# A change to a kernel

A Trainium2 kernel in raw Bass. Each change is traced through the code before it is run; then its result is given, and at the end why.

## The inputs

From the reference program:

~~~python
kernel_name = 'mk_flamingo_gated_d2_seqx_r4_0a4cf0'
~~~

The reference program's inputs, by name, type and shape:

~~~text
x: float32 [2, 1024, 256]
ctx_1024: float32 [2, 77, 256]
mask_BxS2_bf0: bool [2, 77]
g_xattn: float32 [2]
g_ffn: float32 [2]
L0_xattn_Wq: float32 [256, 256]
L0_xattn_bq: float32 [256]
L0_xattn_Wk: float32 [256, 256]
L0_xattn_bk: float32 [256]
L0_xattn_Wv: float32 [256, 256]
L0_xattn_bv: float32 [256]
L0_ffn_w_gate: float32 [768, 256]
L0_ffn_w_up: float32 [768, 256]
L0_ffn_w_down: float32 [256, 768]
L1_xattn_Wq: float32 [256, 256]
L1_xattn_bq: float32 [256]
L1_xattn_Wk: float32 [256, 256]
L1_xattn_bk: float32 [256]
L1_xattn_Wv: float32 [256, 256]
L1_xattn_bv: float32 [256]
L1_xattn_Wo: float32 [256, 256]
L1_xattn_bo: float32 [256]
L1_xattn_logit_scale: float32 [16]
L1_xattn_bias_table: float32 [257, 16]
L1_ffn_w_red: float32 [256, 16]
L1_ffn_wg: float32 [8, 16]
L1_ffn_W1: float32 [8, 256, 512]
L1_ffn_b1: float32 [8, 512]
L1_ffn_W2: float32 [8, 512, 256]
L1_ffn_b2: float32 [8, 256]
~~~

## The kernel

This version passes the check below. Parts that the changes do not touch are left out, as marked.

~~~python
import numpy as np
import concourse.bass as bass
from concourse import mybir
from contextlib import ExitStack
F32 = mybir.dt.float32
BF16 = mybir.dt.bfloat16
I16 = mybir.dt.int16
U16 = mybir.dt.uint16
I32 = mybir.dt.int32
U8 = mybir.dt.uint8
ALU = mybir.AluOpType
ACT = mybir.ActivationFunctionType
AX = mybir.AxisListType
ds = bass.ds
P = 128
NB, S, D = 2, 1024, 256
NT = NB * S // P
TB = S // P
KEYS = 77
CH = D // P
H, HD = 16, 16
HK = H * KEYS
HQ = 4
HQK = HQ * KEYS
NQ = H // HQ
VE = HD + 1
F = 768
FJ = F // P
BLK = 32
QB = 512
NQB = NB * S // QB
E, HID, G = 8, 512, 16
HJ = HID // P
NS = NT + E - 1
MAXD = 128
NEAR = 2
EXT = NEAR * P + KEYS - 1
ROW = D + 4
NMR, RSTD, COEF, IDC = D, D + 1, D + 2, D + 3
EPS = 1e-5
MAGIC = 1.5 * 2.0 ** 23
QMAX = 32767.0
TINY = 1e-12
NEG = -(2.0 ** 126)
NOWHERE = 1 << 20
class Signals:
    def __init__(self, sem):
# ... lines 48 to 60 left out
        self.consts = sem("consts")
# ... lines 62 to 142 left out
        self.mv_c = sem("mv_c")
        self.rstd_c = sem("rstd_c")
# ... lines 145 to 147 left out
        self.near_sb = sem("near_sb")
# ... lines 149 to 161 left out
        self.x3_done = sem("x3_done")
        self.mv_d = sem("mv_d")
        self.rstd_d = sem("rstd_d")
        self.y_d = sem("y_d")
        self.y4T_ps = sem("y4T_ps")
        self.y4T_sb = sem("y4T_sb")
        self.lg_ps = sem("lg_ps")
        self.lg_sb = sem("lg_sb")
        self.lx_sb = sem("lx_sb")
        self.ex_sb = sem("ex_sb")
        self.oh_sb = sem("oh_sb")
        self.cnt_ps = sem("cnt_ps")
        self.pos_sb = sem("pos_sb")
        self.scattered = sem("scattered")
        self.rows_in0 = sem("rows_in0")
        self.rows_in1 = sem("rows_in1")
        self.ys_sb = sem("ys_sb")
        self.ysT_ps = sem("ysT_ps")
        self.ysT_sb = sem("ysT_sb")
        self.h_ps = sem("h_ps")
        self.hb_sb = sem("hb_sb")
        self.gelu_sb = sem("gelu_sb")
        self.hT_ps = sem("hT_ps")
        self.hT_sb = sem("hT_sb")
        self.eo_ps = sem("eo_ps")
        self.res_sb = sem("res_sb")
        self.rows_out0 = sem("rows_out0")
        self.rows_out1 = sem("rows_out1")
        self.dve_step = sem("dve_step")
        self.act_step = sem("act_step")
        self.pool_step = sem("pool_step")
        self.dve_past = sem("dve_past")
        self.pool_past = sem("pool_past")
class Chain:
    def __init__(self, eng, sem):
        self.eng, self.sem, self.base, self.n = eng, sem, 0, 0
    def mark(self, ins):
        self.n += 1
        ins.then_inc(self.sem, 1)
        return self.base + self.n
    def link(self, ins):
        self.eng.wait_ge(self.sem, self.mark(ins))
    def enter(self, i, per):
        self.done, self.per = self.base + self.n, per
        self.base, self.n = self.done + i * per, 0
    def leave(self, times):
        assert self.n == self.per, (self.n, self.per)
        self.base, self.n = self.done + times * self.per, 0
def flamingo_kernel(nc, a, out):
    ctx = ExitStack()
    with ctx:
        def sb(name, shape, dt=F32):
            return ctx.enter_context(nc.sbuf_tensor(name, shape, dt))
        def sem(name):
            return ctx.enter_context(nc.semaphore(name))
        bank = [ctx.enter_context(nc.psum_tensor(f"bank{i}", [P, 512], F32)) for i in range(8)]
        pb = [b[:, :] for b in bank]
        rows_d = nc.dram_tensor("sorted_rows", [NS * P, ROW], F32).ap()
        ext_d = nc.dram_tensor("bias_by_distance", [H, EXT], F32).ap()
        X = sb("x_rows", [P, NT, ROW])
        XI = X[:, :, :].bitcast(I32)
        YT = sb("yT", [P, CH, NB * S])
        BIGG = sb("big_g", [P, FJ * NB * S])
        BIGU = sb("big_u", [P, FJ * NB * S])
        TMP = sb("tmp", [P, 6144])
        FW = sb("ffn_w", [P, 4608])
        GT = BIGG[:, :].rearrange("p (j n) -> p j n", j=FJ)
        UT_ = BIGU[:, :].rearrange("p (j n) -> p j n", j=FJ)
        def part(reg, off, shape, dt=F32):
            n = int(np.prod(shape[1:]))
            words = n if dt in (F32, I32) else n // 2
            v = reg[0:shape[0], off:off + words]
            if dt != F32:
                v = v.bitcast(dt)
            if len(shape) == 3:
                v = v.rearrange("p (a b) -> p a b", a=shape[1])
            if len(shape) == 4:
                v = v.rearrange("p (a b c) -> p a b c", a=shape[1], b=shape[2])
            return v
        ident = sb("ident", [P, P])
# ... lines 242 to 244 left out
        before = sb("before", [P, P], BF16)
        headof = sb("headof", [P, 8])
        expand = part(BIGU, 10880, [H, D])
        mhalf = sb("mhalf", [P, 4])
        half = sb("half", [E, 1])
        ids = sb("ids", [P, NT], I32)
        slot_i = part(BIGG, 4608, [P, NS, E - 1], I32)
        slot = sb("slot", [P, NS, E - 1])
        rank_i = part(BIGG, 4800, [P, E], I32)
# ... lines 254 to 256 left out
        CTX = part(BIGU, 8192, [KEYS, NB, D])
# ... lines 258 to 263 left out
        CTXT = part(BIGU, 8960, [P, CH, NB * KEYS])
# ... lines 265 to 274 left out
        stat = sb("stat", [P, 4, 6])
        mv = sb("mv", [P, 4, 2])
        ve = sb("ve", [P, 4])
        rstd = sb("rstd", [P, 4])
# ... lines 279 to 281 left out
        WN = part(BIGG, 0, [P, 18 * 8, BLK])
        WUT = part(FW, 0, [P, CH, F])
        WGT = part(FW, CH * F, [P, CH, F])
        WDT = part(FW, 2 * CH * F, [P, FJ, D])
# ... lines 286 to 294 left out
        HF = 3 * QB
# ... lines 296 to 316 left out
        KBD = sb("k_blockdiag", [P, NB * CH * 8, KEYS])
# ... lines 318 to 320 left out
        CM = sb("const_rows", [4, NB, HK], BF16)
# ... lines 322 to 326 left out
        BN = part(TMP, 1024, [P, NEAR * 3, HK], BF16)
# ... lines 328 to 335 left out
        WR = part(BIGU, 11136, [P, CH, G])
        WRT = part(BIGU, 11168, [G, D])
# ... lines 338 to 341 left out
        WGNT = sb("wgnT", [G, E])
        GM = sb("gm", [P, CH, E])
        W1 = part(BIGG, 0, [P, E * CH, HID])
        W2 = part(BIGU, 0, [P, E * HJ, D])
        B1 = part(FW, 0, [P, E * HID])
        B2 = part(TMP, 0, [P, E * D])
        y4 = part(BIGG, 8192, [P, 4, D])
        y4T = part(BIGG, 9216, [P, 4, D])
        LG = part(BIGU, 8192, [P, NT, E])
        LX = part(BIGU, 8320, [P, NT, E])
        LM = sb("lm", [P, NT])
        OH = part(BIGU, 8448, [P, NT, E])
        OHB = sb("onehotb", [P, NT, E], BF16)
        TOT = part(BIGU, 8576, [P, NT, E])
        CUM = part(BIGU, 8704, [P, NT + 1, E])
# ... lines 357 to 359 left out
        start128 = sb("start128", [P, E])
        pos_i = sb("pos_i", [P, NT], I32)
        rid = sb("row_ids", [P, 2], I32)
        eslot = sb("eslot", [P, NS])
        ob = part(BIGG, 8704, [P, 2, D])
        EXPS = sb("exp_of_slot", [P, NS], I32)
        YW = YT[:, :, :].rearrange("p a b -> p (a b)")
        rb = part(YW, 0, [P, 2, ROW])
        ys = part(YW, 520, [P, 2, D])
        ysT = part(YW, 1032, [P, 2, D])
        hb = part(YW, 1544, [P, 2, HID])
        hT = part(YW, 2568, [P, 2, HID])
        res = part(BIGG, 8192, [P, 2, D])
        pad = part(BIGG, 4864, [P, ROW])
        s = Signals(sem)
        block = ctx.enter_context(nc.Block())
        @block.sync
        def _(sp):
            def chunks(w):
                return w.rearrange("(c p) n -> p c n", p=P)
            def column(v):
                return v.rearrange("(c p) -> p c", p=P)
            def row(v):
                return v.rearrange("(a n) -> a n", a=1)
# ... lines 384 to 437 left out
            sp.dma_start(W2.rearrange("p (e c) h -> p e c h", e=E),
                         a["L1_ffn_W2"].rearrange("e (c p) h -> p e c h", p=P)).then_inc(s.ld_w2, 16)
            sp.dma_start(B1, row(a["L1_ffn_b1"].rearrange("e h -> (e h)")).to_broadcast([P, E * HID])).then_inc(s.ld_b1, 16)
            sp.wait_ge(s.x3_done, NT)
            sp.dma_start(B2, row(a["L1_ffn_b2"].rearrange("e h -> (e h)")).to_broadcast([P, E * D])).then_inc(s.ld_b2, 16)
            sp.wait_ge(s.scattered, 16 * NT)
            def rows_in(u, t, after):
                if after is not None:
                    sp.wait_ge(s.res_sb, after)
                sp.dma_start(rb[:, u, :], rows_d[ds(t * P, P), :]).then_inc(s.rows_in0 if u == 0 else s.rows_in1, 16)
            rows_in(0, 0, None)
            rows_in(1, 1, None)
            with sp.Fori(1, NS // 2) as i:
                rows_in(0, 2 * i, 2 * i - 1)
                rows_in(1, 2 * i + 1, 2 * i)
            rows_in(0, NS - 1, NS - 2)
        @block.gpsimd
        def _(pool):
            c = Chain(pool, s.pool_step)
# ... lines 457 to 462 left out
            c.link(pool.affine_select(out=flipb[:, :], in_=flipb[:, :], compare_op=ALU.not_equal, fill=1.0,
                                      base=-(P - 1), pattern=[[1, P]], channel_multiplier=1))
            pool.memset(half[:, :], 0.5)
            pool.memset(mhalf[:, :], -0.5).then_inc(s.consts, 1)
            c.link(pool.affine_select(out=headof[:, :], in_=ones[:, 0:8], compare_op=ALU.is_ge, fill=0.0,
                                      base=0, pattern=[[-HD, 8]], channel_multiplier=1))
            c.link(pool.affine_select(out=headof[:, :], in_=headof[:, :], compare_op=ALU.is_ge, fill=0.0,
# ... lines 470 to 485 left out
            def rstds(t, mv_ready, done, per):
                pool.wait_ge(mv_ready, t + 4)
                pool.sem_inc(s.pool_past, 1)
                c.link(pool.tensor_scalar(ve[:, :], mv[:, :, 1], EPS, None, ALU.add))
                pool.tensor_tensor(rstd[:, :], ve[:, :], mhalf[:, :], ALU.pow).then_inc(done, 1)
            with pool.Fori(0, NT // 4) as i:
                c.enter(i, 2)
                rstds(4 * i, s.mv_a, s.rstd_a, 2)
                rstds(4 * i, s.mv_b, s.rstd_b, 2)
            c.leave(NT // 4)
            pool.wait_ge(s.ld_l1, 16 * 14)
            pool.tensor_scalar(keep, keep8[:, :], -1.0, 1.0, ALU.mult, ALU.add).then_inc(s.keep_sb, 1)
            c.link(pool.tensor_scalar(mrow, mrow8[:, :], NEG, None, ALU.mult))
            mrow3 = mrow.rearrange("p (b k) -> p b k", b=NB)
# ... lines 500 to 523 left out
            def all_max(k, ready, done):
                pool.wait_ge(ready, 1)
                pool.partition_all_reduce(sc[:, k + 1:k + 2], sc[:, k:k + 1], P,
                                          bass.bass_isa.ReduceOp.max).then_inc(done, 1)
            all_max(0, s.ax_sb, s.ar_x)
            all_max(2, s.am_g, s.ar_g)
            all_max(4, s.am_z, s.ar_z)
            all_max(6, s.am_u, s.ar_u)
            all_max(8, s.am_p, s.ar_p)
            for n in range(NEAR):
                pool.wait_ge(s.ld_near, 16 * (n + 1))
                for k in range(3):
                    ins = pool.tensor_copy(BN[:, 3 * n + k, :], bstage)
                    if k < 2:
                        c.link(ins)
                        c.link(pool.tensor_tensor(bstage, bstage, BN[:, 3 * n + k, :], ALU.subtract))
                ins.then_inc(s.near_sb, 1)
            with pool.Fori(0, NT // 4) as i:
                c.enter(i, 1)
                rstds(4 * i, s.mv_c, s.rstd_c, 1)
            c.leave(NT // 4)
            with pool.Fori(0, NT // 4) as i:
                c.enter(i, 1)
                rstds(4 * i, s.mv_d, s.rstd_d, 1)
            c.leave(NT // 4)
            pool.wait_ge(s.pads_written, 16)
            pool.wait_ge(s.pos_sb, 1)
            for t in range(NT):
                pool.indirect_dma_start(rows_d, bass.IndirectOffsetOnAxis(pos_i[:, t:t + 1], 0),
                                        X[:, t, :], None).then_inc(s.scattered, 16)
            def rows_out(u, t):
                pool.wait_ge(s.res_sb, t + 1)
                pool.sem_inc(s.pool_past, 1)
                pool.indirect_dma_start(out.rearrange("b s d -> (b s) d"),
                                        bass.IndirectOffsetOnAxis(rid[:, u:u + 1], 0),
                                        res[:, u, :], None, bounds_check=NB * S - 1,
                                        oob_is_err=False).then_inc(s.rows_out0 if u == 0 else s.rows_out1, 16)
            with pool.Fori(0, NS // 2) as i:
                rows_out(0, 2 * i)
# ... lines 563 to 567 left out
        def _(act):
            c = Chain(act, s.act_step)
            def copy(out_, in_, ready, n, done, **k):
                act.wait_ge(ready, n)
                act.activation(out_, in_, ACT.Copy, **k).then_inc(done, 1)
            act.wait_ge(s.ld_l0, 16 * 9)
            act.activation(tg[:, :], gates[:, :], ACT.Tanh).then_inc(s.tg_sb, 1)
            act.wait_ge(s.tg_sb, 1)
            copy(CTXT, pb[0][:, 0:2 * NB * KEYS].rearrange("p (c n) -> p c n", c=CH), s.ctxT_ps, 1, s.ctxT_sb)
# ... lines 577 to 607 left out
            with act.Fori(0, NQB) as q:
                for j in range(FJ):
                    copy(GT[:, j, ds(q * QB, QB)], pb[j], s.gu_ps, FJ * q + j + 1, s.gu_sb)
            act.wait_ge(s.scal_g, 1)
            with act.Fori(0, NQB) as q:
                c.enter(q, 2)
                for h in range(2):
# ... lines 615 to 631 left out
            def ints(q):
                copy(UT_[:, :, ds(q * QB, QB)], GT[:, :, ds(q * QB, QB)], s.tq_p, q + 1, s.no_done, bias=-MAGIC)
# ... lines 634 to 644 left out
            def pair(t):
                for u in range(2):
                    for ci in range(CH):
                        act.wait_ge(s.q_ps, t + u + 1)
                        ins = act.activation(qT[:, u, ci * P:(ci + 1) * P], pb[u][:, ci * P:(ci + 1) * P], ACT.Identity,
                                             bias=bq1[:, ci:ci + 1])
                    ins.then_inc(s.q_sb, 1)
                for k in range(2 * NQ + 2):
                    if k < 2 * NQ:
                        e4 = e_[:, k // NQ, (k % NQ) * HQK:(k % NQ + 1) * HQK]
                        act.wait_ge(s.e_sub, NQ * t + k + 1)
                        act.activation(e4, e4, ACT.Exp).then_inc(s.e_exp, 1)
                    if k >= 2:
                        m = k - 2
                        copy(pT[:, m // NQ, (m % NQ) * 512:(m % NQ + 1) * 512], pb[6 + m % 2][0:KEYS, :],
                             s.pT_ps, NQ * t + m + 1, s.pT_sb)
                        if m == NQ + 1:
                            copy(attT[:, 0, :], pb[0][:, 0:D], s.attT_ps, t + 1, s.attT_sb)
                copy(attT[:, 1, :], pb[1][:, 0:D], s.attT_ps, t + 2, s.attT_sb)
            for b in range(NB):
                pair(b * TB)
                with act.Fori(0, (TB - NEAR) // 2) as i:
                    pair(b * TB + NEAR + 2 * i)
            with act.Fori(0, NT // 4) as i:
                for u in range(4):
                    copy(y4T[:, u, :], pb[u][:, 0:D], s.y4T_ps, 4 * i + u + 1, s.y4T_sb)
            act.wait_ge(s.lx_sb, 1)
            act.activation(LX, LX, ACT.Exp).then_inc(s.ex_sb, 1)
            def expert(u, t, rows):
                act.wait_ge(s.rows_in0 if u == 0 else s.rows_in1, rows)
                act.activation(ys[:, u, :], rb[:, u, 0:D], ACT.Identity, scale=rb[:, u, RSTD:RSTD + 1],
                               bias=rb[:, u, NMR:NMR + 1]).then_inc(s.ys_sb, 1)
            def transposed(u, t):
                copy(ysT[:, u, :], pb[u][:, 0:D], s.ysT_ps, t + 1, s.ysT_sb)
            def gelu(u, t):
                act.wait_ge(s.hb_sb, t + 1)
                act.activation(hb[:, u, :], hb[:, u, :], ACT.Gelu).then_inc(s.gelu_sb, 1)
            with act.Fori(0, NS // 2) as i:
                for u in range(2):
                    expert(u, 2 * i + u, 16 * (i + 1))
                for u in range(2):
                    transposed(u, 2 * i + u)
                for u in range(2):
                    gelu(u, 2 * i + u)
            expert(0, NS - 1, 16 * (NS // 2 + 1))
            transposed(0, NS - 1)
            gelu(0, NS - 1)
        @block.vector
        def _(dve):
            c = Chain(dve, s.dve_step)
            def stats(tiles, ready, after=None):
                if after is not None:
                    dve.wait_ge(*after)
                    dve.sem_inc(s.dve_past, 1)
                marks = [c.mark(dve.bn_stats(stat[:, u, :], x)) for u, x in enumerate(tiles)]
                dve.wait_ge(s.dve_step, marks[3])
                dve.sem_inc(s.dve_past, 1)
                for u in range(4):
                    dve.bn_aggr(mv[:, u, :], stat[:, u, :]).then_inc(ready, 1)
            def normalise(u, y, x):
                return dve.tensor_scalar(y, x, mv[:, u, 0:1], rstd[:, u:u + 1], ALU.subtract, ALU.mult)
            def rows(t):
                return X[:, ds(t, 1), 0:D].rearrange("p a d -> p (a d)")
# ... lines 708 to 745 left out
            def scalar(k, in_, op0, s1, op1=None, s2=None):
                c.link(dve.tensor_scalar(sc[:, k:k + 1], in_, s1, s2, op0, op1 if op1 is not None else ALU.bypass))
# ... lines 748 to 849 left out
            with dve.Fori(0, NT // 4) as i:
# ... lines 851 to 856 left out
                stats([rows(t + u) for u in range(4)], s.mv_c, (s.dve_step, mk))
                dve.wait_ge(s.rstd_c, i + 1)
                for u in range(4):
                    dve.wait_ge(s.y3T_ps, t + u + 1)
                    normalise(u, y3[:, u, :], rows(t + u)).then_inc(s.y_c, 1)
            c.leave(NT // 4)
            def pair(t, i, per):
                c.enter(i, per)
                def head_out(u):
                    dve.wait_ge(s.o_ps, t + u + 1)
                    o = pb[u][:, 0:H * VE].rearrange("p (h d) -> p h d", d=VE)
                    c.link(dve.reciprocal(rd[:, u, :], o[:, :, HD]))
                    dve.tensor_tensor(att[:, u, :].rearrange("p (h d) -> p h d", d=HD), o[:, :, 0:HD],
                                      rd[:, u, :].unsqueeze(2).to_broadcast([P, H, HD]), ALU.mult).then_inc(s.att_sb, 1)
                def residual(u):
                    dve.wait_ge(s.wo_ps, t + u + 1)
                    dve.tensor_tensor(rows(t + u), pb[u][:, 0:D], rows(t + u), ALU.add).then_inc(s.x3_done, 1)
                for k in range(2 * NQ):
                    u, hq = k // NQ, k % NQ
                    if k == NQ + 3:
                        head_out(0)
                    s4 = pb[2 + k % 4][:, 0:HQK].rearrange("p (h k) -> p h k", h=HQ)
                    m4 = mx[:, k % 2, :]
                    dve.wait_ge(s.s_ps, NQ * t + k + 1)
                    c.link(dve.tensor_reduce(m4, s4, AX.X, ALU.max))
                    dve.tensor_tensor(e_[:, u, hq * HQK:(hq + 1) * HQK].rearrange("p (h k) -> p h k", h=HQ), s4,
                                      m4.unsqueeze(2).to_broadcast([P, HQ, KEYS]), ALU.subtract).then_inc(s.e_sub, 1)
                residual(0)
                head_out(1)
                residual(1)
            per = 2 * NQ + 2
            for b in range(NB):
                pair(b * TB, 0, per)
                c.leave(1)
                with dve.Fori(0, (TB - NEAR) // 2) as i:
                    pair(b * TB + NEAR + 2 * i, i, per)
                c.leave((TB - NEAR) // 2)
            with dve.Fori(0, NT // 4) as i:
                c.enter(i, 8)
                t = 4 * i
                stats([rows(t + u) for u in range(4)], s.mv_d, (s.x3_done, t + 4))
                dve.wait_ge(s.rstd_d, i + 1)
                for u in range(4):
                    normalise(u, y4[:, u, :], rows(t + u)).then_inc(s.y_d, 1)
                dve.tensor_copy(X[:, ds(t, 4), RSTD], rstd[:, :])
                dve.scalar_tensor_tensor(X[:, ds(t, 4), NMR], mv[:, :, 0], -1.0, rstd[:, :], ALU.mult, ALU.mult)
                for u in range(4):
                    dve.wait_ge(s.lg_ps, t + u + 1)
                    c.mark(dve.tensor_copy(LG[:, ds(t + u, 1), :].rearrange("p a e -> p (a e)"), pb[4 + u][:, 0:E]))
            c.leave(NT // 4)
            dve.wait_ge(s.dve_step, c.base)
            c.link(dve.tensor_reduce(LM[:, :], LG, AX.X, ALU.max))
            LMB = LM[:, :].unsqueeze(2).to_broadcast([P, NT, E])
            dve.tensor_tensor(LX, LG, LMB, ALU.subtract).then_inc(s.lx_sb, 1)
            c.link(dve.tensor_tensor(OH, LG, LMB, ALU.is_ge))
            c.link(dve.tensor_tensor(OH, OH, rank[:, :].unsqueeze(1).to_broadcast([P, NT, E]), ALU.mult))
# ... lines 913 to 940 left out
            c.link(dve.tensor_reduce(eslot[:, :], slot[:, :, :], AX.X, ALU.add))
            dve.tensor_copy(EXPS[:, :], eslot[:, :]).then_inc(s.slots_sb, 1)
            dve.wait_ge(s.slots_sb, 1)
            dve.wait_ge(s.ld_b1, 16)
            dve.wait_ge(s.ld_b2, 16)
            def bias1(u, t, e):
                dve.wait_ge(s.h_ps, t + 1)
                dve.tensor_tensor(hb[:, u, :], pb[2 + u], B1[:, ds(e * HID, HID)], ALU.add).then_inc(s.hb_sb, 1)
            def hidden(u, t):
                dve.wait_ge(s.hT_ps, t + 1)
                dve.tensor_copy(hT[:, u, :], pb[4 + u]).then_inc(s.hT_sb, 1)
            def result(u, t, e):
                dve.wait_ge(s.eo_ps, t + 1)
                dve.tensor_copy(rid[:, u:u + 1], rb[:, u, IDC:IDC + 1].bitcast(I32))
                c.link(dve.tensor_tensor(ob[:, u, :], pb[6 + u][:, 0:D], B2[:, ds(e * D, D)], ALU.add))
                dve.scalar_tensor_tensor(res[:, u, :], ob[:, u, :], rb[:, u, COEF:COEF + 1], rb[:, u, 0:D],
                                         ALU.mult, ALU.add).then_inc(s.res_sb, 1)
            def experts(us, t, waits):
                es = [dve.value_load(EXPS[0:1, ds(t + u, 1)], min_val=0, max_val=E - 1) for u in us]
                for u in us:
                    bias1(u, t + u, es[u])
                for u in us:
                    hidden(u, t + u)
                for u in us:
                    if waits is not None:
                        dve.wait_ge(s.rows_out0 if u == 0 else s.rows_out1, waits)
                    result(u, t + u, es[u])
            c.enter(0, 2)
            experts((0, 1), 0, None)
            c.leave(1)
            with dve.Fori(1, NS // 2) as i:
                c.enter(i - 1, 2)
                experts((0, 1), 2 * i, 16 * i)
            c.leave(NS // 2 - 1)
            c.enter(0, 1)
            experts((0,), NS - 1, 16 * (NS // 2))
            c.leave(1)
        @block.tensor
        def _(pe):
            def mm(out_, lhsT, rhs, first, last):
                return pe.matmul(out_, lhsT=lhsT, rhs=rhs, start=first, stop=last)
            pe.wait_ge(s.consts, 1)
            pe.wait_ge(s.ld_l0, 16 * 9)
            for ci in range(CH):
# ... lines 985 to 1019 left out
            def transposed(ps, y, done):
                for ci in range(CH):
                    ins = pe.transpose(ps[:, ci * P:(ci + 1) * P], y[:, ci * P:(ci + 1) * P], ident[:, :])
                ins.then_inc(done, 1)
# ... lines 1024 to 1067 left out
            WF = BIGG[:, 0:4608]
# ... lines 1069 to 1096 left out
            def y3_in(q):
                for u in range(4):
                    pe.wait_ge(s.y_c, 4 * q + u + 1)
                    if q:
                        pe.wait_ge(s.y3T_sb, 4 * q + u - 3)
                    transposed(pb[4 + u], y3[:, u, :], s.y3T_ps)
# ... lines 1103 to 1106 left out
                if q:
                    y3_in(q - 1)
            y3_in(NQB - 1)
            def pair(b, t, near):
                for u in range(2):
                    pe.wait_ge(s.y3T_sb, NT)
                    for dj in range(CH):
                        for ci in range(CH):
                            ins = mm(pb[u][:, dj * P:(dj + 1) * P], WQ1[:, ci, dj * P:(dj + 1) * P],
                                     YT[:, ci, ds((t + u) * P, P)], ci == 0, ci == CH - 1)
                    ins.then_inc(s.q_ps, 1)
                def scores(k):
                    u, hq = k // NQ, k % NQ
                    ps = pb[2 + k % 4][:, 0:HQK]
                    cols = slice(hq * HQK, (hq + 1) * HQK)
                    ci, n = hq // 2, (b * CH + hq // 2) * 8 + (hq % 2) * HQ
                    mm(ps, qT[:, u, ci * P:(ci + 1) * P], KBD[:, n:n + HQ, :].rearrange("p h k -> p (h k)"), True, False)
                    if near:
                        for m in range(3):
                            mm(ps, flipb[:, :], BN[:, 3 * u + m, cols], False, False)
                    ins = mm(ps, onesb[0:1 if near else 4, :], CM[0:1 if near else 4, b, cols], False, True)
                    ins.then_inc(s.s_ps, 1)
# ... lines 1129 to 1142 left out
                def project_in(u):
                    pe.wait_ge(s.att_sb, t + u + 1)
                    transposed(pb[u], att[:, u, :], s.attT_ps)
# ... lines 1146 to 1164 left out
                project(1)
                pe.wait_ge(s.x3_done, t + 2)
            pe.wait_ge(s.kbd_sb, 1)
            pe.wait_ge(s.wo_sb, 1)
            pe.wait_ge(s.ld_const, 16 * 7)
            pe.wait_ge(s.near_sb, NEAR)
            for b in range(NB):
                pair(b, b * TB, True)
                with pe.Fori(0, (TB - NEAR) // 2) as i:
                    pair(b, b * TB + NEAR + 2 * i, False)
            with pe.Fori(0, NT // 4) as i:
                for u in range(4):
                    pe.wait_ge(s.y_d, 4 * i + u + 1)
                    transposed(pb[u], y4[:, u, :], s.y4T_ps)
                for u in range(4):
                    pe.wait_ge(s.y4T_sb, 4 * i + u + 1)
                    for ci in range(CH):
                        ins = mm(pb[4 + u][:, 0:E], y4T[:, u, ci * P:(ci + 1) * P], GM[:, ci, :], ci == 0, ci == CH - 1)
                    ins.then_inc(s.lg_ps, 1)
            pe.wait_ge(s.oh_sb, 1)
            oh = OHB[:, :, :].rearrange("p t e -> p (t e)")
            mm(pb[0][:, 0:NT * E], before[:, :], oh, True, True)
            mm(pb[1][:, 0:NT * E], onesb[:, :], oh, True, True).then_inc(s.cnt_ps, 1)
            pe.wait_ge(s.pos_sb, 1)
            pe.wait_ge(s.slots_sb, 1)
            pe.wait_ge(s.ld_w1, 16)
            pe.wait_ge(s.ld_w2, 16)
            def experts(us, t):
                es = [pe.value_load(EXPS[0:1, ds(t + u, 1)], min_val=0, max_val=E - 1) for u in us]
                W1f = W1.rearrange("p n h -> p (n h)")
                W2f = W2.rearrange("p n h -> p (n h)")
                for u in us:
                    pe.wait_ge(s.ys_sb, t + u + 1)
                    transposed(pb[u], ys[:, u, :], s.ysT_ps)
                for u in us:
                    pe.wait_ge(s.ysT_sb, t + u + 1)
                    for ci in range(CH):
                        ins = mm(pb[2 + u], ysT[:, u, ci * P:(ci + 1) * P], W1f[:, ds(es[u] * (CH * HID) + ci * HID, HID)],
                                 ci == 0, ci == CH - 1)
                    ins.then_inc(s.h_ps, 1)
                for u in us:
                    pe.wait_ge(s.gelu_sb, t + u + 1)
                    for j in range(HJ):
                        ins = pe.transpose(pb[4 + u][:, j * P:(j + 1) * P], hb[:, u, j * P:(j + 1) * P], ident[:, :])
                    ins.then_inc(s.hT_ps, 1)
                for u in us:
                    pe.wait_ge(s.hT_sb, t + u + 1)
                    for j in range(HJ):
                        ins = mm(pb[6 + u][:, 0:D], hT[:, u, j * P:(j + 1) * P], W2f[:, ds(es[u] * (HJ * D) + j * D, D)],
                                 j == 0, j == HJ - 1)
                    ins.then_inc(s.eo_ps, 1)
                pe.wait_ge(s.res_sb, t + len(us))
            with pe.Fori(0, NS // 2) as i:
                experts((0, 1), 2 * i)
            experts((0,), NS - 1)
_INS = ["x", "ctx_1024", "mask_BxS2_bf0", "g_xattn", "g_ffn",
        "L0_xattn_Wq", "L0_xattn_bq", "L0_xattn_Wk", "L0_xattn_bk", "L0_xattn_Wv", "L0_xattn_bv",
        "L0_ffn_w_gate", "L0_ffn_w_up", "L0_ffn_w_down",
# ... lines 1223 to 1225 left out
def kernel(**inputs):
# ... lines 1227 to 1230 left out
    for name in _INS:
        v = np.ascontiguousarray(inputs[name])
        arrays[f"in_{name}"] = v
        args[name] = nc.dram_tensor(f"in_{name}", v.shape, mybir.dt.from_np(v.dtype), kind="ExternalInput").ap()
    out = nc.dram_tensor("out_0", (NB, S, D), F32, kind="ExternalOutput").ap()
# ... lines 1236 to 1239 left out
~~~

## The check

Each version is built for the chip and then run in the instruction-level simulator with its race detector on. The run must end, and the outputs must be finite and agree with the reference within bounds. A version can fail by a data race, a semaphore race, a deadlock, NaN or inf, wrong values, a read of memory that it has not written, or a refusal by the build. The simulator fills memory that was never written with NaN and refuses most reads of bytes that still belong to an earlier tile.

## Change 1, to the kernel above

~~~diff
--- before.py
+++ after.py
@@ -32,6 +32,7 @@
 E, HID, G = 8, 512, 16
 HJ = HID // P
 NS = NT + E - 1
+NP = NS // 2
 MAXD = 128
 NEAR = 2
 EXT = NEAR * P + KEYS - 1
@@ -166,15 +167,14 @@
         self.y4T_ps = sem("y4T_ps")
         self.y4T_sb = sem("y4T_sb")
         self.lg_ps = sem("lg_ps")
-        self.lg_sb = sem("lg_sb")
         self.lx_sb = sem("lx_sb")
         self.ex_sb = sem("ex_sb")
         self.oh_sb = sem("oh_sb")
         self.cnt_ps = sem("cnt_ps")
         self.pos_sb = sem("pos_sb")
         self.scattered = sem("scattered")
-        self.rows_in0 = sem("rows_in0")
-        self.rows_in1 = sem("rows_in1")
+        self.rows_in = sem("rows_in")
+        self.more_rows_in = sem("more_rows_in")
         self.ys_sb = sem("ys_sb")
         self.ysT_ps = sem("ysT_ps")
         self.ysT_sb = sem("ysT_sb")
@@ -245,8 +245,9 @@
         before = sb("before", [P, P], BF16)
         headof = sb("headof", [P, 8])
         expand = part(BIGU, 10880, [H, D])
-        mhalf = sb("mhalf", [P, 4])
+        mhalf = sb("mhalf", [P, NT])
         half = sb("half", [E, 1])
+        warm = sb("warm", [1, 1])
         ids = sb("ids", [P, NT], I32)
         slot_i = part(BIGG, 4608, [P, NS, E - 1], I32)
         slot = sb("slot", [P, NS, E - 1])
@@ -360,16 +361,19 @@
         start128 = sb("start128", [P, E])
         pos_i = sb("pos_i", [P, NT], I32)
         rid = sb("row_ids", [P, 2], I32)
+        mv4 = sb("mv4", [P, NT, 2])
+        ve4 = sb("ve4", [P, NT])
+        rstd4 = sb("rstd4", [P, NT])
         eslot = sb("eslot", [P, NS])
-        ob = part(BIGG, 8704, [P, 2, D])
         EXPS = sb("exp_of_slot", [P, NS], I32)
         YW = YT[:, :, :].rearrange("p a b -> p (a b)")
-        rb = part(YW, 0, [P, 2, ROW])
-        ys = part(YW, 520, [P, 2, D])
-        ysT = part(YW, 1032, [P, 2, D])
-        hb = part(YW, 1544, [P, 2, HID])
-        hT = part(YW, 2568, [P, 2, HID])
-        res = part(BIGG, 8192, [P, 2, D])
+        rb = [part(BIGG, 8192, [P, NP + 1, ROW]), part(BIGU, 8192, [P, NP, ROW])]
+        ys = part(YW, 0, [P, 2, D])
+        ysT = part(YW, 512, [P, 2, D])
+        hb = part(YW, 1024, [P, 2, HID])
+        hT = part(YW, 2048, [P, 2, HID])
+        res = part(YW, 3072, [P, 2, D])
+        ob = part(YW, 3584, [P, 2, D])
         pad = part(BIGG, 4864, [P, ROW])
         s = Signals(sem)
         block = ctx.enter_context(nc.Block())
@@ -441,16 +445,11 @@
             sp.wait_ge(s.x3_done, NT)
             sp.dma_start(B2, row(a["L1_ffn_b2"].rearrange("e h -> (e h)")).to_broadcast([P, E * D])).then_inc(s.ld_b2, 16)
             sp.wait_ge(s.scattered, 16 * NT)
-            def rows_in(u, t, after):
-                if after is not None:
-                    sp.wait_ge(s.res_sb, after)
-                sp.dma_start(rb[:, u, :], rows_d[ds(t * P, P), :]).then_inc(s.rows_in0 if u == 0 else s.rows_in1, 16)
-            rows_in(0, 0, None)
-            rows_in(1, 1, None)
-            with sp.Fori(1, NS // 2) as i:
-                rows_in(0, 2 * i, 2 * i - 1)
-                rows_in(1, 2 * i + 1, 2 * i)
-            rows_in(0, NS - 1, NS - 2)
+            rows_t = rows_d.rearrange("(t p) c -> p t c", p=P)
+            for u in range(2):
+                sp.dma_start(rb[u][:, 0, :], rows_t[:, u, :]).then_inc(s.rows_in, 16)
+            for u in range(2):
+                sp.dma_start(rb[u][:, 1:, :], rows_t[:, 2 + u::2, :]).then_inc(s.more_rows_in, 16)
         @block.gpsimd
         def _(pool):
             c = Chain(pool, s.pool_step)
@@ -463,6 +462,7 @@
             c.link(pool.affine_select(out=flipb[:, :], in_=flipb[:, :], compare_op=ALU.not_equal, fill=1.0,
                                       base=-(P - 1), pattern=[[1, P]], channel_multiplier=1))
             pool.memset(half[:, :], 0.5)
+            pool.memset(warm[:, :], 0.0)
             pool.memset(mhalf[:, :], -0.5).then_inc(s.consts, 1)
             c.link(pool.affine_select(out=headof[:, :], in_=ones[:, 0:8], compare_op=ALU.is_ge, fill=0.0,
                                       base=0, pattern=[[-HD, 8]], channel_multiplier=1))
@@ -487,7 +487,7 @@
                 pool.wait_ge(mv_ready, t + 4)
                 pool.sem_inc(s.pool_past, 1)
                 c.link(pool.tensor_scalar(ve[:, :], mv[:, :, 1], EPS, None, ALU.add))
-                pool.tensor_tensor(rstd[:, :], ve[:, :], mhalf[:, :], ALU.pow).then_inc(done, 1)
+                pool.tensor_tensor(rstd[:, :], ve[:, :], mhalf[:, 0:4], ALU.pow).then_inc(done, 1)
             with pool.Fori(0, NT // 4) as i:
                 c.enter(i, 2)
                 rstds(4 * i, s.mv_a, s.rstd_a, 2)
@@ -530,6 +530,10 @@
             all_max(4, s.am_z, s.ar_z)
             all_max(6, s.am_u, s.ar_u)
             all_max(8, s.am_p, s.ar_p)
+            with pool.Fori(0, NT // 4) as i:
+                c.enter(i, 1)
+                rstds(4 * i, s.mv_c, s.rstd_c, 1)
+            c.leave(NT // 4)
             for n in range(NEAR):
                 pool.wait_ge(s.ld_near, 16 * (n + 1))
                 for k in range(3):
@@ -538,21 +542,16 @@
                         c.link(ins)
                         c.link(pool.tensor_tensor(bstage, bstage, BN[:, 3 * n + k, :], ALU.subtract))
                 ins.then_inc(s.near_sb, 1)
-            with pool.Fori(0, NT // 4) as i:
-                c.enter(i, 1)
-                rstds(4 * i, s.mv_c, s.rstd_c, 1)
-            c.leave(NT // 4)
-            with pool.Fori(0, NT // 4) as i:
-                c.enter(i, 1)
-                rstds(4 * i, s.mv_d, s.rstd_d, 1)
-            c.leave(NT // 4)
+            pool.wait_ge(s.mv_d, NT)
+            c.link(pool.tensor_scalar(ve4[:, :], mv4[:, :, 1], EPS, None, ALU.add))
+            pool.tensor_tensor(rstd4[:, :], ve4[:, :], mhalf[:, :], ALU.pow).then_inc(s.rstd_d, 1)
             pool.wait_ge(s.pads_written, 16)
             pool.wait_ge(s.pos_sb, 1)
             for t in range(NT):
                 pool.indirect_dma_start(rows_d, bass.IndirectOffsetOnAxis(pos_i[:, t:t + 1], 0),
                                         X[:, t, :], None).then_inc(s.scattered, 16)
             def rows_out(u, t):
-                pool.wait_ge(s.res_sb, t + 1)
+                pool.wait_ge(s.res_sb, 2 + t + 1)
                 pool.sem_inc(s.pool_past, 1)
                 pool.indirect_dma_start(out.rearrange("b s d -> (b s) d"),
                                         bass.IndirectOffsetOnAxis(rid[:, u:u + 1], 0),
@@ -570,6 +569,7 @@
             def copy(out_, in_, ready, n, done, **k):
                 act.wait_ge(ready, n)
                 act.activation(out_, in_, ACT.Copy, **k).then_inc(done, 1)
+            act.wait_ge(s.consts, 1)
             act.wait_ge(s.ld_l0, 16 * 9)
             act.activation(tg[:, :], gates[:, :], ACT.Tanh).then_inc(s.tg_sb, 1)
             act.wait_ge(s.tg_sb, 1)
@@ -608,6 +608,7 @@
             with act.Fori(0, NQB) as q:
                 for j in range(FJ):
                     copy(GT[:, j, ds(q * QB, QB)], pb[j], s.gu_ps, FJ * q + j + 1, s.gu_sb)
+            act.activation(warm[:, :], warm[:, :], ACT.Sigmoid)
             act.wait_ge(s.scal_g, 1)
             with act.Fori(0, NQB) as q:
                 c.enter(q, 2)
@@ -662,33 +663,45 @@
                             copy(attT[:, 0, :], pb[0][:, 0:D], s.attT_ps, t + 1, s.attT_sb)
                 copy(attT[:, 1, :], pb[1][:, 0:D], s.attT_ps, t + 2, s.attT_sb)
             for b in range(NB):
-                pair(b * TB)
                 with act.Fori(0, (TB - NEAR) // 2) as i:
-                    pair(b * TB + NEAR + 2 * i)
+                    pair(b * TB + 2 * i)
+                pair(b * TB + TB - NEAR)
             with act.Fori(0, NT // 4) as i:
                 for u in range(4):
-                    copy(y4T[:, u, :], pb[u][:, 0:D], s.y4T_ps, 4 * i + u + 1, s.y4T_sb)
+                    copy(y4T[:, u, :], pb[u][:, 0:D], s.y4T_ps, 4 + 4 * i + u + 1, s.y4T_sb)
             act.wait_ge(s.lx_sb, 1)
             act.activation(LX, LX, ACT.Exp).then_inc(s.ex_sb, 1)
-            def expert(u, t, rows):
-                act.wait_ge(s.rows_in0 if u == 0 else s.rows_in1, rows)
-                act.activation(ys[:, u, :], rb[:, u, 0:D], ACT.Identity, scale=rb[:, u, RSTD:RSTD + 1],
-                               bias=rb[:, u, NMR:NMR + 1]).then_inc(s.ys_sb, 1)
-            def transposed(u, t):
-                copy(ysT[:, u, :], pb[u][:, 0:D], s.ysT_ps, t + 1, s.ysT_sb)
-            def gelu(u, t):
-                act.wait_ge(s.hb_sb, t + 1)
+            def normalised(u, i):
+                row = rb[u][:, ds(i, 1), :].rearrange("p a c -> p (a c)")
+                act.activation(ys[:, u, :], row[:, 0:D], ACT.Identity, scale=row[:, RSTD:RSTD + 1],
+                               bias=row[:, NMR:NMR + 1]).then_inc(s.ys_sb, 1)
+            def transposed(u, i):
+                copy(ysT[:, u, :], pb[u][:, 0:D], s.ysT_ps, 2 * i + u + 1, s.ysT_sb)
+            def gelu(u, i):
+                act.wait_ge(s.hb_sb, 2 * i + u + 1)
                 act.activation(hb[:, u, :], hb[:, u, :], ACT.Gelu).then_inc(s.gelu_sb, 1)
-            with act.Fori(0, NS // 2) as i:
-                for u in range(2):
-                    expert(u, 2 * i + u, 16 * (i + 1))
-                for u in range(2):
-                    transposed(u, 2 * i + u)
-                for u in range(2):
-                    gelu(u, 2 * i + u)
-            expert(0, NS - 1, 16 * (NS // 2 + 1))
-            transposed(0, NS - 1)
-            gelu(0, NS - 1)
+            act.activation(warm[:, :], warm[:, :], ACT.Gelu)
+            act.wait_ge(s.rows_in, 16 * 2)
+            for u in range(2):
+                normalised(u, 0)
+            for u in range(2):
+                transposed(u, 0)
+            act.wait_ge(s.more_rows_in, 16 * 2)
+            for u in range(2):
+                normalised(u, 1)
+            def step(i, now, nxt, nxt2):
+                gelu(0, i)
+                for u in nxt:
+                    transposed(u, i + 1)
+                if len(now) > 1:
+                    gelu(1, i)
+                for u in nxt2:
+                    normalised(u, i + 2)
+            with act.Fori(0, NP - 2) as i:
+                step(i, (0, 1), (0, 1), (0, 1))
+            step(NP - 2, (0, 1), (0, 1), (0,))
+            step(NP - 1, (0, 1), (0,), ())
+            step(NP, (0,), (), ())
         @block.vector
         def _(dve):
             c = Chain(dve, s.dve_step)
@@ -860,7 +873,7 @@
                     dve.wait_ge(s.y3T_ps, t + u + 1)
                     normalise(u, y3[:, u, :], rows(t + u)).then_inc(s.y_c, 1)
             c.leave(NT // 4)
-            def pair(t, i, per):
+            def pair(t, tile, i, per):
                 c.enter(i, per)
                 def head_out(u):
                     dve.wait_ge(s.o_ps, t + u + 1)
@@ -870,7 +883,7 @@
                                       rd[:, u, :].unsqueeze(2).to_broadcast([P, H, HD]), ALU.mult).then_inc(s.att_sb, 1)
                 def residual(u):
                     dve.wait_ge(s.wo_ps, t + u + 1)
-                    dve.tensor_tensor(rows(t + u), pb[u][:, 0:D], rows(t + u), ALU.add).then_inc(s.x3_done, 1)
+                    dve.tensor_tensor(rows(tile + u), pb[u][:, 0:D], rows(tile + u), ALU.add).then_inc(s.x3_done, 1)
                 for k in range(2 * NQ):
                     u, hq = k // NQ, k % NQ
                     if k == NQ + 3:
@@ -884,26 +897,38 @@
                 residual(0)
                 head_out(1)
                 residual(1)
-            per = 2 * NQ + 2
+                dve.wait_ge(s.x3_done, t + 2)
+                dve.sem_inc(s.dve_past, 1)
+                for u in range(2):
+                    mk = c.mark(dve.bn_stats(stat[:, u, :], rows(tile + u)))
+                dve.wait_ge(s.dve_step, mk)
+                dve.sem_inc(s.dve_past, 1)
+                for u in range(2):
+                    mk = c.mark(dve.bn_aggr(mv[:, u, :], stat[:, u, :]))
+                dve.wait_ge(s.dve_step, mk)
+                dve.tensor_copy(mv4[:, ds(tile, 2), :], mv[:, 0:2, :]).then_inc(s.mv_d, 2)
+            per = 2 * NQ + 6
             for b in range(NB):
-                pair(b * TB, 0, per)
+                with dve.Fori(0, (TB - NEAR) // 2) as i:
+                    pair(b * TB + 2 * i, b * TB + NEAR + 2 * i, i, per)
+                c.leave((TB - NEAR) // 2)
+                pair(b * TB + TB - NEAR, b * TB, 0, per)
                 c.leave(1)
-                with dve.Fori(0, (TB - NEAR) // 2) as i:
-                    pair(b * TB + NEAR + 2 * i, i, per)
-                c.leave((TB - NEAR) // 2)
+            dve.sem_inc(s.y4T_ps, 4)
+            dve.wait_ge(s.rstd_d, 1)
             with dve.Fori(0, NT // 4) as i:
-                c.enter(i, 8)
-                t = 4 * i
-                stats([rows(t + u) for u in range(4)], s.mv_d, (s.x3_done, t + 4))
-                dve.wait_ge(s.rstd_d, i + 1)
-                for u in range(4):
-                    normalise(u, y4[:, u, :], rows(t + u)).then_inc(s.y_d, 1)
-                dve.tensor_copy(X[:, ds(t, 4), RSTD], rstd[:, :])
-                dve.scalar_tensor_tensor(X[:, ds(t, 4), NMR], mv[:, :, 0], -1.0, rstd[:, :], ALU.mult, ALU.mult)
-                for u in range(4):
-                    dve.wait_ge(s.lg_ps, t + u + 1)
-                    c.mark(dve.tensor_copy(LG[:, ds(t + u, 1), :].rearrange("p a e -> p (a e)"), pb[4 + u][:, 0:E]))
+                c.enter(i, 1)
+                for u in range(4):
+                    t = 4 * i + u
+                    dve.wait_ge(s.y4T_ps, t + 1)
+                    dve.tensor_scalar(y4[:, u, :], rows(t), mv4[:, ds(t, 1), 0], rstd4[:, ds(t, 1)],
+                                      ALU.subtract, ALU.mult).then_inc(s.y_d, 1)
+                dve.wait_ge(s.lg_ps, i + 1)
+                c.mark(dve.tensor_copy(LG[:, ds(4 * i, 4), :],
+                                       pb[4][:, 0:4 * E].rearrange("p (t e) -> p t e", e=E)))
             c.leave(NT // 4)
+            dve.tensor_copy(X[:, :, RSTD], rstd4[:, :])
+            dve.scalar_tensor_tensor(X[:, :, NMR], mv4[:, :, 0], -1.0, rstd4[:, :], ALU.mult, ALU.mult)
             dve.wait_ge(s.dve_step, c.base)
             c.link(dve.tensor_reduce(LM[:, :], LG, AX.X, ALU.max))
             LMB = LM[:, :].unsqueeze(2).to_broadcast([P, NT, E])
@@ -943,37 +968,44 @@
             dve.wait_ge(s.slots_sb, 1)
             dve.wait_ge(s.ld_b1, 16)
             dve.wait_ge(s.ld_b2, 16)
-            def bias1(u, t, e):
-                dve.wait_ge(s.h_ps, t + 1)
+            def bias1(u, i):
+                e = dve.value_load(EXPS[0:1, ds(2 * i + u, 1)], min_val=0, max_val=E - 1)
+                dve.wait_ge(s.h_ps, 2 * i + u + 1)
                 dve.tensor_tensor(hb[:, u, :], pb[2 + u], B1[:, ds(e * HID, HID)], ALU.add).then_inc(s.hb_sb, 1)
-            def hidden(u, t):
-                dve.wait_ge(s.hT_ps, t + 1)
+            def hidden(u, i):
+                dve.wait_ge(s.hT_ps, 2 * i + u + 1)
                 dve.tensor_copy(hT[:, u, :], pb[4 + u]).then_inc(s.hT_sb, 1)
-            def result(u, t, e):
-                dve.wait_ge(s.eo_ps, t + 1)
-                dve.tensor_copy(rid[:, u:u + 1], rb[:, u, IDC:IDC + 1].bitcast(I32))
+            def result(u, i, first=False):
+                row = rb[u][:, ds(i, 1), :].rearrange("p a c -> p (a c)")
+                e = dve.value_load(EXPS[0:1, ds(2 * i + u, 1)], min_val=0, max_val=E - 1)
+                if not first:
+                    dve.wait_ge(s.rows_out0 if u == 0 else s.rows_out1, 16 * i)
+                dve.tensor_copy(rid[:, u:u + 1], row[:, IDC:IDC + 1].bitcast(I32))
+                dve.wait_ge(s.eo_ps, 2 * i + u + 1)
                 c.link(dve.tensor_tensor(ob[:, u, :], pb[6 + u][:, 0:D], B2[:, ds(e * D, D)], ALU.add))
-                dve.scalar_tensor_tensor(res[:, u, :], ob[:, u, :], rb[:, u, COEF:COEF + 1], rb[:, u, 0:D],
+                dve.scalar_tensor_tensor(res[:, u, :], ob[:, u, :], row[:, COEF:COEF + 1], row[:, 0:D],
                                          ALU.mult, ALU.add).then_inc(s.res_sb, 1)
-            def experts(us, t, waits):
-                es = [dve.value_load(EXPS[0:1, ds(t + u, 1)], min_val=0, max_val=E - 1) for u in us]
-                for u in us:
-                    bias1(u, t + u, es[u])
-                for u in us:
-                    hidden(u, t + u)
-                for u in us:
-                    if waits is not None:
-                        dve.wait_ge(s.rows_out0 if u == 0 else s.rows_out1, waits)
-                    result(u, t + u, es[u])
+            def step(i, now, prev, first=False):
+                for u in now:
+                    bias1(u, i)
+                for u in prev:
+                    result(u, i - 1, first)
+                for u in now:
+                    hidden(u, i)
+            dve.sem_inc(s.res_sb, 2)
+            dve.wait_ge(s.rows_in, 16 * 2)
+            dve.wait_ge(s.more_rows_in, 16 * 2)
+            step(0, (0, 1), ())
             c.enter(0, 2)
-            experts((0, 1), 0, None)
+            step(1, (0, 1), (0, 1), True)
             c.leave(1)
-            with dve.Fori(1, NS // 2) as i:
-                c.enter(i - 1, 2)
-                experts((0, 1), 2 * i, 16 * i)
-            c.leave(NS // 2 - 1)
-            c.enter(0, 1)
-            experts((0,), NS - 1, 16 * (NS // 2))
+            with dve.Fori(2, NP) as i:
+                c.enter(i - 2, 2)
+                step(i, (0, 1), (0, 1))
+            c.leave(NP - 2)
+            c.enter(0, 3)
+            step(NP, (0,), (0, 1))
+            step(NP + 1, (), (0,))
             c.leave(1)
         @block.tensor
         def _(pe):
@@ -1107,13 +1139,13 @@
                 if q:
                     y3_in(q - 1)
             y3_in(NQB - 1)
-            def pair(b, t, near):
+            def pair(b, t, tile, near):
                 for u in range(2):
                     pe.wait_ge(s.y3T_sb, NT)
                     for dj in range(CH):
                         for ci in range(CH):
                             ins = mm(pb[u][:, dj * P:(dj + 1) * P], WQ1[:, ci, dj * P:(dj + 1) * P],
-                                     YT[:, ci, ds((t + u) * P, P)], ci == 0, ci == CH - 1)
+                                     YT[:, ci, ds((tile + u) * P, P)], ci == 0, ci == CH - 1)
                     ins.then_inc(s.q_ps, 1)
                 def scores(k):
                     u, hq = k // NQ, k % NQ
@@ -1167,11 +1199,11 @@
             pe.wait_ge(s.kbd_sb, 1)
             pe.wait_ge(s.wo_sb, 1)
             pe.wait_ge(s.ld_const, 16 * 7)
-            pe.wait_ge(s.near_sb, NEAR)
             for b in range(NB):
-                pair(b, b * TB, True)
                 with pe.Fori(0, (TB - NEAR) // 2) as i:
-                    pair(b, b * TB + NEAR + 2 * i, False)
+                    pair(b, b * TB + 2 * i, b * TB + NEAR + 2 * i, False)
+                pe.wait_ge(s.near_sb, NEAR)
+                pair(b, b * TB + TB - NEAR, b * TB, True)
             with pe.Fori(0, NT // 4) as i:
                 for u in range(4):
                     pe.wait_ge(s.y_d, 4 * i + u + 1)
@@ -1179,8 +1211,9 @@
                 for u in range(4):
                     pe.wait_ge(s.y4T_sb, 4 * i + u + 1)
                     for ci in range(CH):
-                        ins = mm(pb[4 + u][:, 0:E], y4T[:, u, ci * P:(ci + 1) * P], GM[:, ci, :], ci == 0, ci == CH - 1)
-                    ins.then_inc(s.lg_ps, 1)
+                        ins = mm(pb[4][:, u * E:(u + 1) * E], y4T[:, u, ci * P:(ci + 1) * P], GM[:, ci, :],
+                                 ci == 0, ci == CH - 1)
+                ins.then_inc(s.lg_ps, 1)
             pe.wait_ge(s.oh_sb, 1)
             oh = OHB[:, :, :].rearrange("p t e -> p (t e)")
             mm(pb[0][:, 0:NT * E], before[:, :], oh, True, True)
@@ -1189,34 +1222,48 @@
             pe.wait_ge(s.slots_sb, 1)
             pe.wait_ge(s.ld_w1, 16)
             pe.wait_ge(s.ld_w2, 16)
-            def experts(us, t):
-                es = [pe.value_load(EXPS[0:1, ds(t + u, 1)], min_val=0, max_val=E - 1) for u in us]
-                W1f = W1.rearrange("p n h -> p (n h)")
-                W2f = W2.rearrange("p n h -> p (n h)")
-                for u in us:
-                    pe.wait_ge(s.ys_sb, t + u + 1)
-                    transposed(pb[u], ys[:, u, :], s.ysT_ps)
-                for u in us:
-                    pe.wait_ge(s.ysT_sb, t + u + 1)
-                    for ci in range(CH):
-                        ins = mm(pb[2 + u], ysT[:, u, ci * P:(ci + 1) * P], W1f[:, ds(es[u] * (CH * HID) + ci * HID, HID)],
-                                 ci == 0, ci == CH - 1)
-                    ins.then_inc(s.h_ps, 1)
-                for u in us:
-                    pe.wait_ge(s.gelu_sb, t + u + 1)
-                    for j in range(HJ):
-                        ins = pe.transpose(pb[4 + u][:, j * P:(j + 1) * P], hb[:, u, j * P:(j + 1) * P], ident[:, :])
-                    ins.then_inc(s.hT_ps, 1)
-                for u in us:
-                    pe.wait_ge(s.hT_sb, t + u + 1)
-                    for j in range(HJ):
-                        ins = mm(pb[6 + u][:, 0:D], hT[:, u, j * P:(j + 1) * P], W2f[:, ds(es[u] * (HJ * D) + j * D, D)],
-                                 j == 0, j == HJ - 1)
-                    ins.then_inc(s.eo_ps, 1)
-                pe.wait_ge(s.res_sb, t + len(us))
-            with pe.Fori(0, NS // 2) as i:
-                experts((0, 1), 2 * i)
-            experts((0,), NS - 1)
+            W1f = W1.rearrange("p n h -> p (n h)")
+            W2f = W2.rearrange("p n h -> p (n h)")
+            def inputs(u, i):
+                pe.wait_ge(s.ys_sb, 2 * i + u + 1)
+                transposed(pb[u], ys[:, u, :], s.ysT_ps)
+            def layer1(u, i):
+                e = pe.value_load(EXPS[0:1, ds(2 * i + u, 1)], min_val=0, max_val=E - 1)
+                pe.wait_ge(s.ysT_sb, 2 * i + u + 1)
+                for ci in range(CH):
+                    ins = mm(pb[2 + u], ysT[:, u, ci * P:(ci + 1) * P], W1f[:, ds(e * (CH * HID) + ci * HID, HID)],
+                             ci == 0, ci == CH - 1)
+                ins.then_inc(s.h_ps, 1)
+            def hiddenT(u, i):
+                pe.wait_ge(s.gelu_sb, 2 * i + u + 1)
+                for j in range(HJ):
+                    ins = pe.transpose(pb[4 + u][:, j * P:(j + 1) * P], hb[:, u, j * P:(j + 1) * P], ident[:, :])
+                ins.then_inc(s.hT_ps, 1)
+            def layer2(u, i):
+                e = pe.value_load(EXPS[0:1, ds(2 * i + u, 1)], min_val=0, max_val=E - 1)
+                pe.wait_ge(s.res_sb, 2 * i + u + 1)
+                pe.wait_ge(s.hT_sb, 2 * i + u + 1)
+                for j in range(HJ):
+                    ins = mm(pb[6 + u][:, 0:D], hT[:, u, j * P:(j + 1) * P], W2f[:, ds(e * (HJ * D) + j * D, D)],
+                             j == 0, j == HJ - 1)
+                ins.then_inc(s.eo_ps, 1)
+            def step(i, now, nxt, prev):
+                for u in now:
+                    layer1(u, i)
+                for u in nxt:
+                    inputs(u, i + 1)
+                for u in prev:
+                    layer2(u, i - 1)
+                for u in now:
+                    hiddenT(u, i)
+            for u in range(2):
+                inputs(u, 0)
+            step(0, (0, 1), (0, 1), ())
+            with pe.Fori(1, NP - 1) as i:
+                step(i, (0, 1), (0, 1), (0, 1))
+            step(NP - 1, (0, 1), (0,), (0, 1))
+            step(NP, (0,), (), (0, 1))
+            step(NP + 1, (), (), (0,))
 _INS = ["x", "ctx_1024", "mask_BxS2_bf0", "g_xattn", "g_ffn",
         "L0_xattn_Wq", "L0_xattn_bq", "L0_xattn_Wk", "L0_xattn_bk", "L0_xattn_Wv", "L0_xattn_bv",
         "L0_ffn_w_gate", "L0_ffn_w_up", "L0_ffn_w_down",
~~~

### Trace

1. The diff, hunk by hunk.
   - `NP = NS // 2` is 23 // 2 = 11.
   - Semaphores: `lg_sb`, `rows_in0/1` go; `rows_in`, `more_rows_in` come.
   - `mhalf` widens to 16 columns; `warm`, `mv4`, `ve4`, `rstd4` are new.
   - `rb` becomes two resident arrays in BIGG/BIGU; `ys`, `ysT`, `hb`, `hT`, `res`, `ob` move in YW.
   - SP: four row loads replace the slot loop.
   - Pool: `rstds` for `mv_c` moves before the near tables; one 16-column rstd follows `mv_d`; `rows_out` offset by 2.
   - ACT: `warm` activations, far pairs first, `y4T_ps` offset by 4, pipelined expert loop.
   - DVE: `pair` takes `tile` and makes layer-norm statistics; logits come four per bank; experts are skewed.
   - PE: same pair order, one logits bank, skewed experts.

2. Space. `rb[0]` is 12 × 260 = 3120 words, 8192 to 11312 of BIGG's 12288. `rb[1]` is 2860 words, 8192 to 11052 of BIGU's 12288. W1 and W2 each end at 8192. YW pieces end at 3584 + 512 = 4096, the size of YT. The fixed growth is a few hundred bytes per partition.

3. Row loads. `rows_t[:, 2 + u::2, :]` gives tiles 2,4..22 (11) for u=0 and 3..21 (10) for u=1; the destinations hold 11 and 10. Each semaphore has two DMAs and is waited only at 32, its full total, so no partial count is trusted.

4. Does `rb` overwrite live data? SP waits `scattered` 256; Pool scatters after `pos_sb`. `y4`/`y4T` were consumed before `cnt_ps`. `rb[1]` covers LG, LX, OH, TOT, CUM. After `pos_sb`, DVE computes `eslot` from `slot`, which has its own tensor, as has `start128`. The lines between are left out; nothing printed reads a BIGU piece there.

5. Pair counters. Trips for b=0: t=0,2,4 with tiles 2,4,6, then t=6 with tile 0; b=1: t=8,10,12, then 14 with tile 8. Every tile is met once. DVE, ACT and PE use the same t order; `YT` and `rows` use `tile`. Chain marks: 8 reduces + 2 reciprocals + 2 bn_stats + 2 bn_aggr = 14 = `2 * NQ + 6`. `wait_ge(s.x3_done, t + 2)` covers the residuals before bn_stats; `mk` covers aggr before the copy to `mv4`. `mv_d` gets 8 × 2 = 16 = NT.

6. Is the near work now exposed? PE starts far pairs without `near_sb`, so Pool may fill BN from `bstage` meanwhile. BN has its reader behind `pe.wait_ge(s.near_sb, NEAR)`. Whether `bstage` shares bytes with attention buffers is in left-out lines. B2 over TMP still waits `x3_done` 16, past the last near pair. For deadlock: Pool waits `mv_c`, and no printed step leading to `mv_c` waits `near_sb`; SP's order is unseen.

7. Logits. DVE adds 4 to `y4T_ps`, then waits t+1. For t=0..3 the seed satisfies it; t=4 needs 5, tile 0 transposed; t=15 needs 16, tile 11 transposed. Thus `y4[:, u]` is free. ACT waits 5..20. Could PE's increment precede the seed? PE first waits `y_d`, produced after the seed on DVE, so no.

8. Bank 4 holds four closed groups at columns 0, 8, 16, 24. Each `start` clears bits, not data, as the Trainium skill's PSUM page states, and no group is open when the next begins. The next trip's write needs `y_d` 4(i+1)+1, from a tensor_scalar behind the LG copy; the PSUM page says VectorE's queue is strict FIFO. `lg_ps` is incremented once per trip and waited as i+1. Chain marks per trip: 1.

9. `X` columns RSTD and NMR are written after the loop, before the work leading to `pos_sb`. `rstd4` and `mv4` are ready through `rstd_d` 1 and DVE's earlier waits. Pool's pow has 16 columns on every operand.

10. `warm` is memset before the `consts` increment and ACT now waits `consts`. Sigmoid and Gelu touch it in place; between them ACT passes through many waits on its own later signals. Closed.

11. Expert pipeline, ACT and PE. Trip i=0: PE layer1(0,0), layer1(1,0), inputs(0,1), inputs(1,1), hiddenT. Is `ysT[1]` overwritten before layer1(1,0) reads it, since `transposed(1, 1)` precedes `gelu(1, 0)`? It waits `ysT_ps` 4, from a transpose issued after layer1(1,0); the TensorE page has matmuls completing in program order. `ys[u]` for i+2 follows the `ysT_ps` wait of i+1. Bank u is refilled after layer1 waited `ysT_sb`. Bank 2+u is rewritten after `gelu_sb`, hence after bias1.

12. Expert pipeline, DVE. `hb[u]` at i+1 follows `hidden(u, i)`, which waited `hT_ps`. `hT[u]` at i follows `result(u, i-1)`, which waited `eo_ps`. Bank 4+u is refilled behind layer2's `hT_sb` wait. Bank 6+u: layer2 waits `res_sb` 2i+u+1 with seed 2; tile t=2 needs 3, result 0 done; t=22 needs 23, result 20 done. The output DMA waits t+3, exactly result t done.

13. `res` and `rid`: result(u,i) waits `rows_out` 16·i; i=1 needs 16, tile u stored; i=11 needs 176, eleven stores of u=0. `first` covers only i=0. Chain: 2 per step, nine loop trips with `leave(NP - 2)`, then 3 = 2 + 1 with `enter(0, 3)`. ACT normalises 2+2, nine trips of 2, then one: 23. Gelu: 18 + 2 + 2 + 1 = 23.

14. Cycle test at a middle trip i=5: PE layer2(4) needs hidden(4), which needs hiddenT(4) and result(3), which needs layer2(3) of PE step 4. ACT gelu(5) needs bias1(5), which needs layer1(5), ahead of layer2(4) on PE. Every dependence points earlier. At the tail, layer2(0,11) needs hT_sb 23 from DVE step 11. No cycle.

15. Operand legality. `mv4[:, ds(t, 1), 0]`, `rstd4[:, ds(t, 1)]` and `row[:, COEF:COEF + 1]` are pointer scalars at loop-dependent offsets, as are ACT's scale and bias. Shapes are [P,1] F32. Printed code earlier used static ones; the Trainium skill does not say a register offset is barred. PE and DVE also hold more `value_load` results than before; no limit is printed.

16. Weighing: no printed line gives a failure. The riskiest new access is the bulk load into `rb[1]` over the routing scratch, closed as far as shown by `sp.wait_ge(s.scattered, 16 * NT)` behind `pos_sb`. Remaining doubts are the unseen place of `bstage`, the unseen routing lines, and dynamic pointer scalars. The forecast is a pass.

Verdict before the run: it passes the check (chance of passing: 71 in 100).

### Result

The version passed the check.

## Why change 1 passed

A near version failed with a semaphore race:

~~~text
SemaphoreRace: Activation (I-1059) waits for semaphore $228 rows_in >= 32, which can be met by SP (I-105) (incremented it to 16), SP (I-106) (incremented it to 32) and also by SP (I-107) (incremented it to 48), SP (I-108) (incremented it to 64): on hardware the wait may pass after either.
~~~

From that version to this one:

~~~diff
--- before.py
+++ after.py
@@ -168,5 +168,4 @@
         self.y4T_sb = sem("y4T_sb")
         self.lg_ps = sem("lg_ps")
-        self.lg_sb = sem("lg_sb")
         self.lx_sb = sem("lx_sb")
         self.ex_sb = sem("ex_sb")
@@ -176,4 +175,5 @@
         self.scattered = sem("scattered")
         self.rows_in = sem("rows_in")
+        self.more_rows_in = sem("more_rows_in")
         self.ys_sb = sem("ys_sb")
         self.ysT_ps = sem("ysT_ps")
@@ -450,5 +450,5 @@
                 sp.dma_start(rb[u][:, 0, :], rows_t[:, u, :]).then_inc(s.rows_in, 16)
             for u in range(2):
-                sp.dma_start(rb[u][:, 1:, :], rows_t[:, 2 + u::2, :]).then_inc(s.rows_in, 16)
+                sp.dma_start(rb[u][:, 1:, :], rows_t[:, 2 + u::2, :]).then_inc(s.more_rows_in, 16)
         @block.gpsimd
         def _(pool):
@@ -687,5 +687,5 @@
             for u in range(2):
                 transposed(u, 0)
-            act.wait_ge(s.rows_in, 16 * 4)
+            act.wait_ge(s.more_rows_in, 16 * 2)
             for u in range(2):
                 normalised(u, 1)
@@ -905,6 +905,8 @@
                 dve.sem_inc(s.dve_past, 1)
                 for u in range(2):
-                    dve.bn_aggr(mv4[:, ds(tile + u, 1), :].rearrange("p a k -> p (a k)"), stat[:, u, :]).then_inc(s.mv_d, 1)
-            per = 2 * NQ + 4
+                    mk = c.mark(dve.bn_aggr(mv[:, u, :], stat[:, u, :]))
+                dve.wait_ge(s.dve_step, mk)
+                dve.tensor_copy(mv4[:, ds(tile, 2), :], mv[:, 0:2, :]).then_inc(s.mv_d, 2)
+            per = 2 * NQ + 6
             for b in range(NB):
                 with dve.Fori(0, (TB - NEAR) // 2) as i:
@@ -992,5 +994,6 @@
                     hidden(u, i)
             dve.sem_inc(s.res_sb, 2)
-            dve.wait_ge(s.rows_in, 16 * 4)
+            dve.wait_ge(s.rows_in, 16 * 2)
+            dve.wait_ge(s.more_rows_in, 16 * 2)
             step(0, (0, 1), ())
             c.enter(0, 2)
~~~

The place most easily broken is the new row load. SP now issues four DMAs back to back with no wait between them, while Activation wants to start once the first two have landed. `act.wait_ge(s.rows_in, 16 * 2)` means "tiles 0 and 1 are in `rb`" only if nothing else can raise `rows_in` to 32. Here the bulk loads end in `.then_inc(s.more_rows_in, 16)`, so `rows_in` totals 2 × 16 = 32, and both it and `more_rows_in` are waited on only at that total, by Activation and by the Vector engine.

The near version put all four loads on `rows_in`, total 64, with waits at 32 and 64. The message names the result: the wait for 32 "can be met by" I-105 and I-106 and also by I-107 and I-108. The deciding rule is the message's. The Trainium skill's DMA page gives the ground: a DMA's increment is up to 16 separate engine completions, and DMAs sharing a semaphore can fill each other's count. In the near version, `normalised(u, 0)` could therefore start on rows that had not landed; that consequence was not run. The old kernel kept a semaphore per buffer, `rows_in0` and `rows_in1`, and from the third load on waited on `res_sb` before refilling that buffer.

On a chip. No chip run of this version is shown, and a pass in the simulator leaves that open.

The trace in hindsight. The forecast was right. Step 3 decided it: two DMAs per semaphore, each waited on only at 32, "so no partial count is trusted", which is the difference from the near version that removes the reported race; that diff also drops `lg_sb` and sends `bn_aggr` through `mv` before a copy to `mv4`, which the message does not concern. On recount, 11 and 10 bulk tiles, 14 marks per pair, 23 tiles normalised all hold. Step 15's "hold more `value_load` results" is not shown; the printed lines show four calls per loop trip instead of two, each used inside its own function. Steps 4 and 6 rested partly on left-out routing lines and the unseen place of `bstage`. The pass settles, for this check, those two doubts and the build's acceptance of loop-dependent pointer scalars.

To carry over. When several DMAs are issued without waits between them and a consumer needs only the first ones, check that each wait asks for the full total of its semaphore, leaving out increments ordered after the wait or after the increments it counts, and that later loads not so ordered count on another one.
